# A change to a kernel

A Trainium2 kernel in raw Bass. Each change is traced through the code before it is run; then its result is given, and at the end why.

## The inputs

The reference program's inputs, by name, type and shape:

~~~text
x: float32 [4096, 128]
adj: float32 [4096, 4096]
L0_gnn_W_proj: float32 [128, 128]
L0_gnn_b_proj: float32 [128]
L0_gnn_W_gcn: float32 [128, 128]
L0_gnn_b_gcn: float32 [128]
L0_ffn_Wg: float32 [8, 128]
L0_ffn_bg: float32 [8]
L0_ffn_W1: float32 [8, 512, 128]
L0_ffn_b1: float32 [8, 512]
L0_ffn_W2: float32 [8, 128, 512]
L0_ffn_b2: float32 [8, 128]
~~~

## The kernel

This version passes the check below. Parts that the changes do not touch are left out, as marked.

~~~python
import numpy as np
import concourse.bass as bass
from concourse import mybir
from contextlib import ExitStack
P = 128
# ... lines 6 to 13 stand in the diff
    ALU, ACT, AX = mybir.AluOpType, mybir.ActivationFunctionType, mybir.AxisListType
    N, D = x.shape
    C = N // P
    TOPK = 350
    EPS = 1e-5
    E, H = b2.shape[0], w1.shape[2]
    HB = H // P
    NB = N // IW
    NK = C // CK
    NBUF = 4
    R = 4
    SEG = P // R
    STEPS = 15
    SUB = IW // P
# ... lines 28 to 36 stand in the diff
    AT_ADD, AT_NORM, AT_TURN, AT_COPY, AT_GATE = 2, 4, 4, 6, 6
# ... lines 38 to 43 left out
    NOWHERE = 1 << 20
    xs = nc.dram_tensor("routed_rows", (E * RS + TS, ROW), fp32).ap()
    ys = nc.dram_tensor("expert_rows", (2 * N, D), fp32).ap()
    ctx = ExitStack()
    with ctx:
        ctx.enter_context(nc.allow_low_precision(reason="counts of at most 128 are exact"))
        def sb(name, shape, dt=fp32):
            return ctx.enter_context(nc.sbuf_tensor(name, shape, dt))
        def sem(name):
            return ctx.enter_context(nc.semaphore(name))
        xres = sb("xres", [P, C, D])
        g_sb = sb("g_sb", [P, C, D])
# ... lines 56 to 62 stand in the diff
        aug = sb("aug", [P, 2, 2, SUB, ROW])
        xnt = sb("xnt", [P, IW])
        t_flat = tbuf[:, :, :, :].rearrange("p a b c -> p (a b c)")
        HC = C // 2
        xnorm = [w.bitcast(fp32).rearrange("p (c d) -> p c d", d=D)
                 for w in (w2h[:, :, :, :].rearrange("p e b d -> p (e b d)"),
                           w2l[:, :, :, :].rearrange("p e b d -> p (e b d)"))]
        xnorm_t = feat_t
# ... lines 71 to 91 stand in the diff
        bg_sb = sb("bg_sb", [P, 1])
# ... lines 93 to 101 stand in the diff
        stats = sb("stats", [P, C, 6])
        mean = sb("mean", [P, C])
        var = sb("var", [P, C])
        rstd = sb("rstd", [P, C])
# ... lines 106 to 147 left out
        p1 = sb("p1", [P, SUB])
        dest = sb("dest", [P, 2, C], i32)
        place = sb("place", [P, Q, E])
# ... lines 151 to 170 stand in the diff
        ps_x2, ps_xn = bank[4], bank[5]
        ps_gate = bank[6][:, 0:SUB * E]
# ... lines 173 to 175 left out
        ps_tie = bank[7][:, 8:10]
        ps_flag = bank[7][:, 16:18]
# ... lines 178 to 188 stand in the diff
        s_dve = sem("s_dve")
        s_xn1 = sem("s_xn1")
        s_tr = sem("s_tr")
# ... lines 192 to 194 left out
        s_gp = sem("s_gp")
# ... lines 196 to 216 left out
        s_spare = sem("s_spare")
# ... lines 218 to 233 left out
        class RouteSems:
            def __init__(self, v):
# ... lines 236 to 238 left out
                self.ns = sem("s_ns" + v)
# ... lines 240 to 245 stand in the diff
                self.df = sem("s_df" + v)
# ... lines 247 to 251 left out
                self.scat = [sem(f"s_scat{i}" + v) for i in range(2)]
        early, general = RoundSems("_early"), RoundSems("_general")
        routed, rerouted = RouteSems(""), RouteSems("_again")
        fixed_early = sem("s_fixed_early")
        s_padb = sem("s_padb")
        s_padd = sem("s_padd")
        s_padr = sem("s_padr")
        s_tab = sem("s_tab")
# ... lines 260 to 267 stand in the diff
        s_y = sem("s_y")
        s_yo = sem("s_yo")
        s_sc = [sem(f"s_sc{i}") for i in range(NX)]
        s_yl = [sem(f"s_yl{i}") for i in range(NK)]
        s_sum = sem("s_sum")
        s_out = sem("s_out")
        def fetch_rows(eng, f, r):
            eng.wait_ge(f.ids, r + 1)
            eng.sem_inc(s_spare, 1)
            for q in range(R):
                row = eng.value_load(ids[0:1, q:q + 1], min_val=0, max_val=N - 1)
                eng.dma_start(rowval[q * SEG:(q + 1) * SEG, :], adj_rows[bass.ds(row, 1), :]
# ... lines 280 to 286 stand in the diff
            eng.sem_inc(s_spare, 1)
            return eng.value_load(redo_i[0:1, 0:1], min_val=0, max_val=N)
        def read_rounds(eng):
            eng.wait_ge(s_nr, 1)
            eng.sem_inc(s_spare, 1)
# ... lines 292 to 314 left out
        def _(sp):
# ... lines 316 to 318 left out
            for n in range(NCH):
                if n >= NBUF:
                    sp.wait_ge(s_sq, n - NBUF + 1)
# ... lines 322 to 329 stand in the diff
                sp.dma_start(xres[:, :, :], x.rearrange("(c p) d -> p c d", p=P)).then_inc(s_xre, 16)
# ... lines 331 to 336 left out
                for i in range(2):
                    sp.wait_ge(rerouted.scat[i], NB // 2 * Q * 16)
# ... lines 339 to 376 stand in the diff
                                 ys[k * N + g * IW:k * N + (g + 1) * IW, :].rearrange("(c p) d -> p c d", p=P)
                                 ).then_inc(s_yl[g], 16)
            sp.wait_ge(s_out, NK * 16)
        @block.gpsimd
        def _(pool):
            links = [0]
            def link(ins):
                links[0] += 1
                ins.then_inc(s_pool, 1)
                pool.wait_ge(s_pool, links[0])
# ... lines 387 to 392 stand in the diff
            for i in range(2):
# ... lines 394 to 400 stand in the diff
            link(pool.affine_select(out=same_row[:, :].rearrange("p (r s) -> p r s", r=R),
                                    in_=ones_bf[:, :].rearrange("p (r s) -> p r s", r=R),
                                    compare_op=ALU.is_ge, fill=0.0, base=0, pattern=grid, channel_multiplier=1))
            link(pool.affine_select(out=same_row[:, :].rearrange("p (r s) -> p r s", r=R),
                                    in_=same_row[:, :].rearrange("p (r s) -> p r s", r=R),
                                    compare_op=ALU.is_ge, fill=0.0, base=SEG - 1, pattern=[[SEG, R], [0, SEG]],
                                    channel_multiplier=-1))
            link(pool.tensor_tensor(before_row[:, :], before[:, :], same_row[:, :], ALU.mult))
            pool.iota(rowid[:, :], [[P, C]], base=1, channel_multiplier=1)
# ... lines 410 to 424 stand in the diff
            pool.tensor_copy(base[:, :], base_i[:, :])
# ... lines 426 to 428 left out
            pool.wait_ge(s_small, 80)
            link(pool.tensor_scalar(b2_f[:, :, :], b2_f[:, :, :], WS, 0.0, ALU.mult, ALU.add))
# ... lines 431 to 457 stand in the diff
                pool.wait_ge(rs.ax, i + 1)
                for k in range(2):
                    for cc in range(SUB):
                        pool.indirect_dma_start(
                            xs, bass.IndirectOffsetOnAxis(ap=slots[:, i % 2, k * SUB + cc:k * SUB + cc + 1], axis=0),
                            aug[:, i % 2, k, cc, :], None).then_inc(rs.scat[i % 2], 16)
# ... lines 464 to 470 stand in the diff
                if i:
# ... lines 472 to 489 left out
        def _(dve):
            chain = [s_dve, 0]
            def link(ins):
                chain[1] += 1
                ins.then_inc(chain[0], 1)
                dve.wait_ge(chain[0], chain[1])
# ... lines 496 to 570 left out
            def add_features(i, b, rs, scale=False):
# ... lines 572 to 576 left out
                for cc in range(SUB):
                    last = dve.bn_stats(stats[:, b * SUB + cc, :], xres[:, b * SUB + cc, :])
                if scale:
                    link(last)
# ... lines 581 to 595 stand in the diff
                                  gate_b[:, :].rearrange("p (o e) -> p o e", o=1).to_broadcast([P, SUB, E]), ALU.add
# ... lines 597 to 603 left out
            def choose_second(i, b, rs):
                first_of_max(masked[:, :, :], m2, oh[:, SUB:Q, :]).then_inc(rs.oh, 1)
                dve.tensor_tensor(ex[:, :], m2[:, :], m1[:, :], ALU.subtract).then_inc(rs.df, 1)
            def probabilities(i, b, rs):
                q = i % 2
                for k in range(2):
                    dve.tensor_copy(aug[:, q, k, :, D].bitcast(i32), dest[:, k, b * SUB:(b + 1) * SUB])
# ... lines 611 to 617 stand in the diff
                q = i % 2
# ... lines 619 to 622 left out
                if i >= 2:
                    dve.wait_ge(rs.scat[q], i // 2 * Q * 16)
                dve.tensor_reduce(slots[:, q, :], place[:, :, :], AX.X, ALU.add)
                dve.tensor_tensor(base[:, :], base[:, :], ps_total, ALU.add).then_inc(rs.sl, 1)
                dve.wait_ge(rs.sl, i + 1)
            def counts_out(ib):
                dve.wait_ge(s_pe, (ib + 1) * NK)
                dve.tensor_copy(count[:, ib * SUB:(ib + 1) * SUB], ps_cnt[ib % 2][:, 0:SUB]).then_inc(s_cnt, 1)
            def mark_positive(n):
# ... lines 632 to 635 left out
                dve.tensor_scalar(mark, abuf[:, n % NBUF, :, :].bitcast(i32), 1.0, None, ALU.min).then_inc(s_raw, 1)
                dve.wait_ge(s_raw, n + 1)
# ... lines 638 to 646 stand in the diff
                if n == FIX:
                    dve.wait_ge(s_const, 1)
# ... lines 649 to 651 left out
                    dve.tensor_tensor(key0[:, :], key0[:, :], rowidf[:, 0:SUB], ALU.mult).then_inc(s_key0, 1)
# ... lines 653 to 670 left out
                for i, b in enumerate(ORDER):
                    if n == START[i] + AT_ADD:
# ... lines 673 to 678 stand in the diff
                        choose_second(i, b, routed)
# ... lines 680 to 687 left out
            dve.tensor_reduce(flagged[:, 1:2], flags[:, 0:SUB], AX.X, ALU.add).then_inc(s_flagged, 1)
# ... lines 689 to 693 left out
            with dve.If(redo > 0):
# ... lines 695 to 717 left out
                dve.wait_ge(s_xre, 16)
# ... lines 719 to 724 stand in the diff
                    assign(b, rerouted)
                chain[:] = before_if
            dve.tensor_copy(pad_i[:, :], base[0:1, :]).then_inc(s_padr, 1)
            first = dve.tensor_tensor(tiles[:, :], base[0:1, :], base_i[0:1, :], ALU.subtract)
            link(first)
# ... lines 730 to 738 stand in the diff
            link(dve.tensor_tensor(jump, past,
                                   skip[:, :].rearrange("p (o e) -> p o e", o=1).to_broadcast(TT), ALU.mult))
            link(dve.tensor_reduce(tile_r[:, :], jump, AX.X, ALU.add))
# ... lines 742 to 769 stand in the diff
                link(dve.tensor_tensor(xb, xb, yin[:, g, 0, :, :], ALU.add))
                dve.tensor_tensor(xb, xb, yin[:, g, 1, :, :], ALU.add).then_inc(s_sum, 1)
        @block.scalar
        def _(act):
# ... lines 774 to 810 left out
            def features_out(f, r):
                act.wait_ge(f.fmm, r + 1)
                act.activation(fixrow[0:R, :], ps_fixrow, ACT.Copy).then_inc(f.frow, 1)
            def relu_rows(f, r):
                act.wait_ge(f.ft, r + 1)
                act.activation(fixed[:, :], ps_fixt[:, 0:R], ACT.Relu, bias=bg_sb[:, 0:1]).then_inc(f.fix, 1)
            def copy_norm(i, rs):
                q = i % 2
                act.wait_ge(rs.r2, i + 1)
# ... lines 820 to 827 stand in the diff
                act.activation(ex[:, :], ex[:, :], ACT.Exp).then_inc(rs.ex, 1)
            def feat_out(ib):
                act.wait_ge(s_pe, (ib + 1) * NK)
                act.activation(feat_t[:, ib * IW:(ib + 1) * IW], ps_feat[ib % 2][:, :], ACT.Relu,
                               bias=bg_sb[:, 0:1]).then_inc(s_ev, 1)
# ... lines 833 to 858 left out
            with act.If(redo > 0):
# ... lines 860 to 863 left out
                    relu_rows(general, r)
# ... lines 865 to 899 stand in the diff
            with act.Fori(1, NT // NX) as g:
                ffn_tiles(g, False)
            y_out(NT - 1, NX - 1, (NX - 1) % 2)
            for g in range(NK):
                act.wait_ge(s_sum, g + 1)
                act.dma_start(out[g * IW:(g + 1) * IW, :].rearrange("(c p) d -> p c d", p=P),
                              xres[:, g * CK:(g + 1) * CK, :]).then_inc(s_out, 16)
        @block.tensor
        def _(pe):
            def transposes(src, dst, done):
                for cc in range(CK):
                    last = pe.transpose(dst[:, cc * P:(cc + 1) * P], src(cc), ident[:, :])
                last.then_inc(done, 1)
            pe.wait_ge(s_ident, 1)
            pe.wait_ge(s_w, 64)
            for g in range(NK + 2):
# ... lines 916 to 926 left out
                if g >= 2:
# ... lines 928 to 930 left out
                    for cc in range(CK):
                        last = pe.matmul(ps_feat[g % 2][:, cc * P:(cc + 1) * P],
                                         h2t[:, g % 2, cc * P:(cc + 1) * P], wg_sb[:, :], start=True, stop=True)
# ... lines 934 to 939 stand in the diff
                pe.matmul(ps_ncand, same_row[:, :], ncand[:, :], start=True, stop=True).then_inc(f.tot, 1)
# ... lines 941 to 945 left out
            def turn_rows(f, r):
                pe.wait_ge(f.keep, r + 1)
                pe.transpose(ps_rowt, rowgt[:, :], ident[:, :]).then_inc(f.rt, 1)
            def row_features(f, r, cs=range(C)):
# ... lines 950 to 952 left out
                if cs[-1] == C - 1:
                    last.then_inc(f.fmm, 1)
            def turn_features(f, r):
                pe.wait_ge(f.frow, r + 1)
                pe.transpose(ps_fixt, fixrow[:, :], ident[:, :]).then_inc(f.ft, 1)
# ... lines 958 to 961 left out
            def normal_transpose(i, rs):
# ... lines 963 to 969 stand in the diff
                    pe.wait_ge(rs.sl, i)
                for cc in range(SUB):
                    dst = ps_gate[:, cc * E:(cc + 1) * E]
                    last = pe.matmul(dst, xnt[:, cc * P:(cc + 1) * P], gate_w[:, :], start=True, stop=True)
                last.then_inc(rs.r3, 1)
# ... lines 975 to 985 left out
            for n in range(END):
                if n < NCH:
# ... lines 988 to 997 left out
                    for s in range(SUB):
                        last = pe.matmul(ps_cnt[ib % 2][:, s:s + 1], ind[:, buf, 0, s * P:(s + 1) * P],
# ... lines 1000 to 1005 stand in the diff
                    total_ties(early, 0)
# ... lines 1007 to 1031 left out
            with pe.If(redo > 0):
# ... lines 1033 to 1041 left out
                for b in range(NB):
                    features_back(b, b, rerouted)
# ... lines 1044 to 1098 stand in the diff
def kernel(**inputs):
# ... lines 1100 to 1103 left out
    N = adj.shape[0]
    C = N // P
    w1, w2, b1 = a["L0_ffn_W1"], a["L0_ffn_W2"], a["L0_ffn_b1"]
    E, H, D = w1.shape
# ... lines 1108 to 1129 left out
~~~

## The check

Each version is built for the chip and then run in the instruction-level simulator with its race detector on. The run must end, and the outputs must be finite and agree with the reference within bounds. A version can fail by a data race, a semaphore race, a deadlock, NaN or inf, wrong values, a read of memory that it has not written, or a refusal by the build. The simulator fills memory that was never written with NaN and refuses most reads of bytes that still belong to an earlier tile.

## Change 1, to the kernel above

~~~diff
--- before.py
+++ after.py
@@ -6,8 +6,9 @@
 IW = 512
 CK = 4
 WS = 128.0
+WX = 16.0
 ROW = 130
-TS = 256
+TS = 128
 def gnn_moe_layer(nc, x, adj_tiles, adj_rows, w_proj, b_proj, w_gcn, b_gcn,
                   w_gate, b_gate, w1, b1, w2, b2, out):
     fp32, bf16, fp16, i32 = mybir.dt.float32, mybir.dt.bfloat16, mybir.dt.float16, mybir.dt.int32
@@ -28,9 +29,14 @@
     PIECES = [(0, C // 2), (C // 2, C)]
     Q = 2 * SUB
     RS = N + TS
-    NT = 2 * N // TS + E
-    NX = 8
+    NH = 2 * N // TS + E
+    NT = NH // 2
+    NX = 6
     AHEAD = 2
+    NHA = NH + 2 * AHEAD
+    PW = 512
+    NPC = E * H // PW
+    WAT = [1 + i for i in range(2 * NPC)]
     NCH = NB * NK
     ORDER = list(range(1, NB // 2 + 1)) + [0] + list(range(NB // 2 + 1, NB))
     START = [19, 27, 35, 43, 49, 55, 60, 67]
@@ -56,7 +62,7 @@
         feat_t = sb("feat_t", [P, N])
         w1h, w1l = sb("w1h", [P, E, H], fp16), sb("w1l", [P, E, H], fp16)
         w2h, w2l = sb("w2h", [P, E, HB, D], fp16), sb("w2l", [P, E, HB, D], fp16)
-        wstage = sb("wstage", [P, E * H // 2])
+        wstage = sb("wstage", [P, 4, PW])
         abuf = sb("abuf", [P, NBUF, CK, IW])
         tbuf = sb("tbuf", [P, NBUF, CK, IW])
         ind = sb("ind", [P, NBUF, CK, IW], bf16)
@@ -71,21 +77,22 @@
         h2t = aug[:, :, :, :, :].rearrange("p a b c d -> p (a b c d)")[:, 0:2 * IW].rearrange("p (a i) -> p a i", a=2)
         a_flat = abuf[:, :, :, :].rearrange("p a b c -> p (a b c)")
         xld = a_flat[:, 0:NX * 2 * ROW].rearrange("p (n s w) -> p n s w", n=NX, s=2)
-        ysb = a_flat[:, 2560:2560 + NX * TS].rearrange("p (n s d) -> p n s d", n=NX, s=2)
-        relu = t_flat[:, 0:2 * HB * TS].rearrange("p (q h s) -> p q h s", q=2, h=HB)
+        ysb = a_flat[:, 2560:2560 + NX * 2 * TS].rearrange("p (n s d) -> p n s d", n=NX, s=2)
         yin = t_flat.rearrange("p (g k c d) -> p g k c d", g=NK, k=2, d=D)
-        t_half = t_flat[:, 2 * HB * TS:].bitcast(fp16)
-        hh = t_half[:, 0:2 * HB * TS].rearrange("p (q h s) -> p q h s", q=2, h=HB)
-        hl = t_half[:, 2 * HB * TS:4 * HB * TS].rearrange("p (q h s) -> p q h s", q=2, h=HB)
-        xh = t_half[:, 4 * HB * TS:4 * HB * TS + 2 * TS].rearrange("p (q s) -> p q s", q=2)
-        xl = t_half[:, 4 * HB * TS + 2 * TS:4 * HB * TS + 4 * TS].rearrange("p (q s) -> p q s", q=2)
+        t_half = t_flat[:, 5632:8192].bitcast(fp16)
+        hh = t_half[:, 0:4 * HB * TS].rearrange("p (q h s) -> p q h s", q=2, h=HB)
+        hl = t_half[:, 4 * HB * TS:8 * HB * TS].rearrange("p (q h s) -> p q h s", q=2, h=HB)
+        xhl = t_half[:, 8 * HB * TS:8 * HB * TS + 8 * TS].rearrange("p (q v s) -> p q v s", q=2, v=2)
         ident = sb("ident", [P, P])
+        ident_h = sb("ident_h", [P, P], fp16)
+        fold = sb("fold", [P, P])
+        nrm = sb("nrm", [P, SUB, D])
         ones_f = sb("ones_f", [P, P])
         ones_bf = sb("ones_bf", [P, P], bf16)
         before = sb("before", [P, P], bf16)
         same_row = sb("same_row", [P, P], bf16)
         before_row = sb("before_row", [P, P], bf16)
-        ones_h = sb("ones_h", [2, P], fp16)
+        ones_h = sb("ones_h", [P, P], fp16)
         wp_sb = sb("wp_sb", [P, D])
         wg_sb = sb("wg_sb", [P, D])
         bp_sb = sb("bp_sb", [P, 1])
@@ -93,9 +100,11 @@
         gate_w = sb("gate_w", [P, E])
         gate_b = sb("gate_b", [P, E])
         b1_sb = sb("b1_sb", [P, E * HB])
-        b2_f = sb("b2_f", [2, E, D])
-        b2_h = sb("b2_h", [2, E, D], fp16)
-        b2_hl = sb("b2_hl", [2, E, D], fp16)
+        b1_f = sb("b1_f", [E * HB, P])
+        b1_h = sb("b1_h", [E * HB, 2, P], fp16)
+        b2_f = wstage[0:2, 0:2, :].rearrange("p a w -> p (a w)").rearrange("p (e d) -> p e d", e=E)
+        b2_h = wstage[0:2, 2, :].bitcast(fp16).rearrange("p (e d) -> p e d", e=E)
+        b2_hl = sb("b2_hl", [P, E, D], fp16)
         pidx = sb("pidx", [P, 1], i32)
         is_p1 = sb("is_p1", [2, 1])
         is_p0 = sb("is_p0", [2, 1])
@@ -151,20 +160,20 @@
         slots = sb("slots", [P, 2, Q], i32)
         base = sb("base", [P, E])
         base_i = sb("base_i", [P, E], i32)
-        pad = sb("pad", [P, 2, ROW])
-        tnum_i = sb("tnum_i", [1, NT + AHEAD, E], i32)
-        tnum = sb("tnum", [1, NT + AHEAD, E])
-        table = wstage[0:1, :].rearrange("o (k t e) -> o k t e", e=E, k=2)
-        past = table[:, 0, 0:NT + AHEAD, :]
-        jump = table[:, 1, 0:NT + AHEAD, :]
+        pad = sb("pad", [P, ROW])
+        tnum_i = sb("tnum_i", [1, NHA, E], i32)
+        tnum = sb("tnum", [1, NHA, E])
+        table = wstage[0:1, :, :].rearrange("o (k x) w -> o k (x w)", k=2).rearrange("o k (t e) -> o k t e", e=E)
+        past = table[:, 0, 0:NHA, :]
+        jump = table[:, 1, 0:NHA, :]
         tiles = sb("tiles", [1, E])
         tiles_i = sb("tiles_i", [1, E], i32)
         ends = sb("ends", [1, E])
         skip = sb("skip", [1, E])
-        tile_e = sb("tile_e", [1, NT + AHEAD])
-        tile_ei = sb("tile_ei", [1, NT + AHEAD], i32)
-        tile_r = sb("tile_r", [1, NT + AHEAD])
-        tile_ri = sb("tile_ri", [1, NT + AHEAD], i32)
+        tile_e = sb("tile_e", [1, NHA])
+        tile_ei = sb("tile_ei", [1, NHA], i32)
+        tile_r = sb("tile_r", [1, NHA])
+        tile_ri = sb("tile_ri", [1, NHA], i32)
         pad_i = sb("pad_i", [1, E], i32)
         bank = [ctx.enter_context(nc.psum_tensor(f"bank{i}", [P, 512], fp32)) for i in range(8)]
         ps_feat, ps_cnt = bank[0:2], bank[2:4]
@@ -178,11 +187,18 @@
         ps_rowt = bank[7][:, 128:256]
         ps_fixrow = bank[7][0:R, 256:256 + D]
         ps_fixt = bank[7][:, 384:384 + P]
+        ps_xt = [bank[4 + q][:, 0:2 * TS].bitcast(fp16) for q in range(2)]
         s_x = [sem(f"s_xpiece{i}") for i in range(len(PIECES))]
         s_w = sem("s_w")
         s_small = sem("s_small")
         s_wst = sem("s_wst")
+        s_fold = sem("s_fold")
+        s_whi = sem("s_whi")
         s_split = sem("s_split")
+        s_b1t = sem("s_b1t")
+        s_b1 = sem("s_b1")
+        s_b1row = sem("s_b1row")
+        s_one = sem("s_one")
         s_const = sem("s_const")
         s_ident = sem("s_ident")
         s_pool = sem("s_pool")
@@ -240,6 +256,8 @@
                 self.xn = sem("s_xn" + v)
                 self.r2 = sem("s_r2" + v)
                 self.xt = sem("s_xt" + v)
+                self.hi = sem("s_hi" + v)
+                self.lo = sem("s_lo" + v)
                 self.ax = sem("s_ax" + v)
                 self.r3 = sem("s_r3" + v)
                 self.score = sem("s_score" + v)
@@ -260,8 +278,7 @@
         s_pads = sem("s_pads")
         s_xl = [sem(f"s_xl{i}") for i in range(NX)]
         s_xp = sem("s_xp")
-        s_xh = sem("s_xh")
-        s_xlo = sem("s_xlo")
+        s_xc = sem("s_xc")
         s_h = sem("s_h")
         s_relu = sem("s_relu")
         s_hs = sem("s_hs")
@@ -280,7 +297,7 @@
                               .rearrange("o (s f) -> s (o f)", s=SEG)).then_inc(f.rows, 16)
         def load_experts(nc, eng, g, n):
             return nc.values_load_multi_w_load_instructions(
-                tile_ei[0:1, bass.ds(g * NX, n)], engines=[eng.engine], min_val=0, max_val=E - 1,
+                tile_ei[0:1, bass.ds(g * (2 * NX), n)], engines=[eng.engine], min_val=0, max_val=E - 1,
                 skip_runtime_bounds_check_because="tile_ei is min(count, E - 1) of nonnegative counts")[1]
         def read_redo(eng):
             eng.wait_ge(s_redo, 1)
@@ -322,8 +339,7 @@
                     sp.wait_ge(s_raw, n - NBUF + 1)
                 sp.dma_start(abuf[:, n % NBUF, :, :], adj_tiles[n // NK, n % NK, :, :, :]).then_inc(s_a[n % NBUF], 16)
             sp.wait_ge(s_padb, 1)
-            sp.dma_start(xs[E * RS:E * RS + TS, :].rearrange("(s p) w -> p s w", p=P), pad[:, :, :]
-                         ).then_inc(s_padd, 16)
+            sp.dma_start(xs[E * RS:E * RS + TS, :], pad[:, :]).then_inc(s_padd, 16)
             redo = read_redo(sp)
             with sp.If(redo > 0):
                 sp.wait_ge(routed.xn, NB)
@@ -339,38 +355,31 @@
             sp.wait_ge(s_padr, 1)
             for e in range(E):
                 row = sp.value_load(pad_i[0:1, e:e + 1], min_val=0, max_val=E * RS - TS)
-                sp.dma_start(xs[bass.ds(row, TS), :].rearrange("(s p) w -> p s w", p=P), pad[:, :, :]
-                             ).then_inc(s_pads, 16)
+                sp.dma_start(xs[bass.ds(row, TS), :], pad[:, :]).then_inc(s_pads, 16)
             sp.wait_ge(s_pads, 16 * E)
             sp.wait_ge(s_padd, 16)
             for i in range(2):
                 sp.wait_ge(routed.scat[i], NB // 2 * Q * 16)
             sp.wait_ge(s_tab, 1)
-            def load_tile(t, u, first=False):
-                if not first:
-                    sp.wait_ge(s_sc[u], (t - u) // NX * 32)
-                    sp.sem_inc(s_spare, 1)
-                row = sp.value_load(tile_ri[0:1, bass.ds(t, 1)], min_val=0, max_val=E * RS)
-                sp.dma_start(xld[:, u, :, :], xs[bass.ds(row, TS), :].rearrange("(s p) w -> p s w", p=P)
-                             ).then_inc(s_xl[u], 16)
+            def load_tile(h, u):
+                for v in range(2):
+                    row = sp.value_load(tile_ri[0:1, bass.ds(h + v, 1)], min_val=0, max_val=E * RS)
+                    sp.dma_start(xld[:, u, v, :], xs[bass.ds(row, TS), :]).then_inc(s_xl[u], 16)
             for u in range(NX):
-                load_tile(u, u, first=True)
+                load_tile(2 * u, u)
             with sp.Fori(1, NT // NX) as g:
                 for u in range(NX):
                     sp.wait_ge(s_sc[u], g * 32)
                     sp.sem_inc(s_spare, 1)
-                    row = sp.value_load(tile_ri[0:1, bass.ds(g * NX + u, 1)], min_val=0, max_val=E * RS)
-                    sp.dma_start(xld[:, u, :, :], xs[bass.ds(row, TS), :].rearrange("(s p) w -> p s w", p=P)
-                                 ).then_inc(s_xl[u], 16)
+                    load_tile(g * (2 * NX) + 2 * u, u)
             for u in range(AHEAD):
                 sp.wait_ge(s_sc[u], NT // NX * 32)
-                row = sp.value_load(tile_ri[0:1, NT + u:NT + u + 1], min_val=0, max_val=E * RS)
-                sp.dma_start(xld[:, u, :, :], xs[bass.ds(row, TS), :].rearrange("(s p) w -> p s w", p=P)
-                             ).then_inc(s_xl[u], 16)
+                load_tile(NH + 2 * u, u)
             for u in range(NX):
                 sp.wait_ge(s_sc[u], NT // NX * 32)
-            sp.wait_ge(s_h, (NT + 1) * HB)
-            sp.wait_ge(s_xlo, NT + AHEAD)
+            sp.wait_ge(s_h, (NT + 1) * 2)
+            sp.wait_ge(s_hs, NT * 2)
+            sp.wait_ge(s_xc, NT + AHEAD)
             for g in range(NK):
                 for k in range(2):
                     sp.dma_start(yin[:, g, k, :, :],
@@ -387,6 +396,13 @@
             link(pool.memset(ident[:, :], 0.0))
             pool.affine_select(out=ident[:, :], in_=ident[:, :], compare_op=ALU.not_equal, fill=1.0, base=0,
                                pattern=[[-1, P]], channel_multiplier=1).then_inc(s_ident, 1)
+            pool.wait_ge(s_ident, 1)
+            link(pool.tensor_scalar(fold[:, :], ident[:, :], WX, 0.0, ALU.mult, ALU.add))
+            link(pool.affine_select(out=fold[:, :], in_=fold[:, :], compare_op=ALU.is_ge, fill=-WX, base=P - 2,
+                                    pattern=[[0, P]], channel_multiplier=-1))
+            link(pool.affine_select(out=fold[:, :], in_=fold[:, :], compare_op=ALU.not_equal, fill=0.0,
+                                    base=-2 * (P - 1), pattern=[[1, P]], channel_multiplier=1))
+            pool.tensor_copy(ident_h[:, :], ident[:, :]).then_inc(s_one, 1)
             pool.dma_start(b1_sb[:, :], b1).then_inc(s_small, 16)
             pool.dma_start(gate_w[:, :], w_gate).then_inc(s_small, 16)
             pool.dma_start(gate_b[:, :], b_gate.rearrange("(o e) -> o e", o=1).to_broadcast([P, E])).then_inc(s_small, 16)
@@ -394,7 +410,7 @@
                 pool.dma_start(b2_f[i:i + 1, :, :], b2.rearrange("(o e) d -> o e d", o=1)).then_inc(s_small, 16)
             pool.memset(ones_bf[:, :], 1.0)
             pool.memset(ones_f[:, :], 1.0)
-            link(pool.memset(ones_h[:, :], 1.0))
+            link(pool.memset(ones_h[:, :], WX))
             link(pool.affine_select(out=before[:, :], in_=ones_bf[:, :], compare_op=ALU.is_ge, fill=0.0, base=-1,
                                     pattern=[[1, P]], channel_multiplier=-1))
             grid = [[-SEG, R], [0, SEG]]
@@ -410,15 +426,15 @@
             pool.iota(dest[:, :, :], [[N, 2], [P, C]], base=0, channel_multiplier=1)
             pool.iota(eidx_i[:, :, :], [[0, SUB], [-1, E]], base=E, channel_multiplier=0)
             pool.iota(base_i[:, :], [[RS, E]], base=0, channel_multiplier=0)
-            pool.iota(tnum_i[:, :, :], [[1, NT + AHEAD], [0, E]], base=0, channel_multiplier=0)
+            pool.iota(tnum_i[:, :, :], [[1, NHA], [0, E]], base=0, channel_multiplier=0)
             link(pool.iota(pidx[:, :], [[0, 1]], base=0, channel_multiplier=1))
             for b in range(STEPS):
                 for k in range(4):
                     pool.memset(bits[:, b, k:k + 1], k << (2 * (STEPS - 1 - b)))
-            pool.memset(pad[:, :, :], 0.0)
+            pool.memset(pad[:, :], 0.0)
             pool.memset(fixrow[:, :], 0.0)
             link(pool.memset(ncand[:, :], float(P)))
-            pool.memset(pad[:, :, D:D + 1].bitcast(i32), NOWHERE).then_inc(s_padb, 1)
+            pool.memset(pad[:, D:D + 1].bitcast(i32), NOWHERE).then_inc(s_padb, 1)
             pool.wait_ge(s_padb, 1)
             pool.tensor_copy(eidx[:, :, :], eidx_i[:, :, :])
             pool.tensor_copy(rowidf[:, :], rowid[:, :])
@@ -431,27 +447,26 @@
             link(pool.tensor_copy(b2_h[:, :, :], b2_f[:, :, :]))
             link(pool.tensor_tensor(b2_f[:, :, :], b2_f[:, :, :], b2_h[:, :, :], ALU.subtract))
             link(pool.tensor_scalar(b2_f[:, :, :], b2_f[:, :, :], is_p1[:, 0:1], 0.0, ALU.mult, ALU.add))
-            link(pool.tensor_scalar(b2_hl[:, :, :], b2_h[:, :, :], is_p0[:, 0:1], 0.0, ALU.mult, ALU.add))
-            pool.tensor_tensor(b2_hl[:, :, :], b2_hl[:, :, :], b2_f[:, :, :], ALU.add).then_inc(s_const, 1)
-            def split_weights():
-                halves = 0
-                for src, hi, lo in ((w1.rearrange("p e h -> p (e h)"), w1h[:, :, :].rearrange("p e h -> p (e h)"),
-                                     w1l[:, :, :].rearrange("p e h -> p (e h)")),
-                                    (w2.rearrange("p e b d -> p (e b d)"),
-                                     w2h[:, :, :, :].rearrange("p e b d -> p (e b d)"),
-                                     w2l[:, :, :, :].rearrange("p e b d -> p (e b d)"))):
-                    for half in range(2):
-                        cols = slice(half * E * H // 2, (half + 1) * E * H // 2)
-                        if halves:
-                            pool.wait_ge(s_split, halves)
-                        pool.dma_start(wstage[:, :], src[:, cols]).then_inc(s_wst, 16)
-                        halves += 1
-                        if halves == 3:
-                            pool.wait_ge(s_tr, NK)
-                        pool.wait_ge(s_wst, halves * 16)
-                        link(pool.tensor_scalar(wstage[:, :], wstage[:, :], WS, 0.0, ALU.mult, ALU.add))
-                        link(pool.tensor_copy(hi[:, cols], wstage[:, :]))
-                        pool.tensor_tensor(lo[:, cols], wstage[:, :], hi[:, cols], ALU.subtract).then_inc(s_split, 1)
+            link(pool.memset(b2_hl[:, :, :], 0.0))
+            link(pool.tensor_scalar(b2_hl[0:2, :, :], b2_h[:, :, :], is_p0[:, 0:1], 0.0, ALU.mult, ALU.add))
+            pool.tensor_tensor(b2_hl[0:2, :, :], b2_hl[0:2, :, :], b2_f[:, :, :], ALU.add).then_inc(s_const, 1)
+            w_in = [w1.rearrange("p e h -> p (e h)"), w2.rearrange("p e b d -> p (e b d)")]
+            def load_weights(i):
+                if i >= 4:
+                    pool.wait_ge(s_split, i - 3)
+                pool.dma_start(wstage[:, i % 4, :], w_in[i // NPC][:, i % NPC * PW:(i % NPC + 1) * PW]
+                               ).then_inc(s_wst, 16)
+            def unit_column():
+                pool.wait_ge(s_gp, NK)
+                row = aug[:, :, :, :, 0:D].bitcast(fp16)
+                pool.memset(row[:, :, :, :, 2 * D - 1:2 * D], 0.0)
+                pool.memset(row[:, :, :, :, D - 1:D], 1.0).then_inc(s_one, 1)
+            def bias_row():
+                pool.wait_ge(s_b1, 2)
+                pool.wait_ge(s_split, NPC)
+                for v, dst in enumerate((w1h, w1l)):
+                    pool.dma_start(dst[P - 1:P, :, :].rearrange("o e (b p) -> o (e b) p", p=P),
+                                   b1_h[:, v, :].rearrange("(o r) p -> o r p", o=1)).then_inc(s_b1row, 16)
             def scatter(i, rs):
                 pool.wait_ge(rs.sl, i + 1)
                 pool.wait_ge(rs.meta, i + 1)
@@ -464,7 +479,13 @@
             def scale(i, b, rs):
                 pool.wait_ge(rs.st, i + 1)
                 norm_scale(pool, link, b * SUB, SUB).then_inc(rs.ns, 1)
-            split_weights()
+            pool.wait_ge(s_const, 1)
+            for i in range(2 * NPC):
+                load_weights(i)
+                if i == 0:
+                    unit_column()
+                if i == NPC + 4:
+                    bias_row()
             for i, b in enumerate(ORDER):
                 if i < NB - 1:
                     scale(i, b, routed)
@@ -581,15 +602,27 @@
                     last = norm_scale(dve, link, b * SUB, SUB)
                 last.then_inc(rs.ns if scale else rs.st, 1)
             def normalise(i, b, rs):
+                dve.wait_ge(rs.ns, i + 1)
+                if i:
+                    dve.wait_ge(rs.r2, i)
+                    dve.wait_ge(rs.lo, i)
+                for cc in range(SUB):
+                    c = b * SUB + cc
+                    last = dve.tensor_scalar(nrm[:, cc, :], xres[:, c, :], mean[:, c:c + 1],
+                                             rstd[:, c:c + 1], ALU.subtract, ALU.mult)
+                last.then_inc(rs.xn, 1)
+            def cut_rows(i, rs):
                 q = i % 2
-                dve.wait_ge(rs.ns, i + 1)
                 if i >= 2:
                     dve.wait_ge(rs.scat[q], i // 2 * Q * 16)
-                for cc in range(SUB):
-                    c = b * SUB + cc
-                    last = dve.tensor_scalar(aug[:, q, 0, cc, 0:D], xres[:, c, :], mean[:, c:c + 1],
-                                             rstd[:, c:c + 1], ALU.subtract, ALU.mult)
-                last.then_inc(rs.xn, 1)
+                if i == 0:
+                    dve.wait_ge(s_one, 2)
+                dve.wait_ge(rs.xn, i + 1)
+                row = aug[:, q, 0, :, 0:D].bitcast(fp16)
+                dve.tensor_copy(row[:, :, 0:D - 1], nrm[:, :, 0:D - 1]).then_inc(rs.hi, 1)
+                dve.wait_ge(rs.hi, i + 1)
+                dve.tensor_tensor(row[:, :, D:2 * D - 1], nrm[:, :, 0:D - 1], row[:, :, 0:D - 1], ALU.subtract
+                                  ).then_inc(rs.lo, 1)
             def choose(i, b, rs):
                 dve.wait_ge(rs.r3, i + 1)
                 dve.tensor_tensor(scores[:, :, :], ps_gate.rearrange("p (c e) -> p c e", e=E),
@@ -611,7 +644,7 @@
                 dve.wait_ge(rs.ex, i + 1)
                 link(dve.tensor_scalar(p1[:, :], ex[:, :], 1.0, None, ALU.add))
                 link(dve.reciprocal(p1[:, :], p1[:, :]))
-                link(dve.tensor_scalar(p1[:, :], p1[:, :], 1.0 / WS, None, ALU.mult))
+                link(dve.tensor_scalar(p1[:, :], p1[:, :], 1.0 / (WS * WX), None, ALU.mult))
                 dve.tensor_copy(aug[:, q, 0, :, D + 1], p1[:, :])
                 dve.tensor_tensor(aug[:, q, 1, :, D + 1], ex[:, :], p1[:, :], ALU.mult).then_inc(rs.meta, 1)
             def assign(i, rs):
@@ -638,9 +671,37 @@
                 dve.tensor_tensor(mark[:, 0:2, :], mark[:, 0:2, :], mark[:, 2:4, :], ALU.add).then_inc(s_half, 1)
                 dve.wait_ge(s_half, n + 1)
                 dve.tensor_tensor(mark[:, 0, :], mark[:, 0, :], mark[:, 1, :], ALU.add).then_inc(s_ind, 1)
+            def split_piece(i):
+                j = i % NPC
+                hi = [w1h[:, j, :], w2h[:, j, :, :].rearrange("p b d -> p (b d)")][i // NPC]
+                lo = [w1l[:, j, :], w2l[:, j, :, :].rearrange("p b d -> p (b d)")][i // NPC]
+                if i < NPC:
+                    dve.wait_ge(s_fold, i + 1)
+                    dve.tensor_copy(hi, bank[4 + i % 2][:, :]).then_inc(s_whi, 1)
+                    dve.wait_ge(s_whi, i + 1)
+                    dve.tensor_tensor(lo, bank[4 + i % 2][:, :], hi, ALU.subtract).then_inc(s_split, 1)
+                else:
+                    dve.wait_ge(s_wst, (i + 1) * 16)
+                    src = wstage[:, i % 4, :]
+                    if i == NPC:
+                        dve.wait_ge(s_tr, NK)
+                    dve.tensor_scalar(hi, src, WS, None, ALU.mult).then_inc(s_whi, 1)
+                    dve.wait_ge(s_whi, i + 1)
+                    dve.scalar_tensor_tensor(lo, src, WS, hi, ALU.mult, ALU.subtract).then_inc(s_split, 1)
+            def split_bias():
+                dve.wait_ge(s_b1t, 1)
+                link(dve.tensor_scalar(b1_f[:, :], bank[7][0:E * HB, 0:P], WX, None, ALU.mult))
+                dve.tensor_copy(b1_h[:, 0, :], b1_f[:, :]).then_inc(s_b1, 1)
+                dve.wait_ge(s_b1, 1)
+                dve.tensor_tensor(b1_h[:, 1, :], b1_f[:, :], b1_h[:, 0, :], ALU.subtract).then_inc(s_b1, 1)
             for n in range(END):
                 if n < NCH:
                     mark_positive(n)
+                for i in range(2 * NPC):
+                    if n == WAT[i]:
+                        split_piece(i)
+                if n == 2:
+                    split_bias()
                 if n >= NK and n % NK == OUT:
                     if n // NK <= NB:
                         counts_out(n // NK - 1)
@@ -673,6 +734,7 @@
                         add_features(i, b, routed, scale=(i == NB - 1))
                     if n == START[i] + AT_NORM:
                         normalise(i, b, routed)
+                        cut_rows(i, routed)
                     if n == START[i] + AT_CHOOSE:
                         choose(i, b, routed)
                     if n == START[i] + AT_SECOND:
@@ -719,6 +781,7 @@
                 for b in range(NB):
                     add_features(b, b, rerouted, scale=True)
                     normalise(b, b, rerouted)
+                    cut_rows(b, rerouted)
                     choose(b, b, rerouted)
                     choose_second(b, b, rerouted)
                     probabilities(b, b, rerouted)
@@ -730,9 +793,8 @@
             link(dve.tensor_scalar(tiles_i[:, :], tiles[:, :], 1.0 / TS, 0.5 - 0.5 / TS, ALU.mult, ALU.add))
             link(dve.tensor_copy(tiles[:, :], tiles_i[:, :]))
             link(dve.tensor_tensor_scan(ends[:, :], ones_f[0:1, 0:E], tiles[:, :], 0.0, ALU.mult, ALU.add))
-            dve.wait_ge(s_split, 4)
             link(dve.tensor_scalar(skip[:, :], tiles[:, :], -float(TS), float(RS), ALU.mult, ALU.add))
-            TT = [1, NT + AHEAD, E]
+            TT = [1, NHA, E]
             link(dve.tensor_tensor(past, tnum[:, :, :],
                                    ends[:, :].rearrange("p (o e) -> p o e", o=1).to_broadcast(TT), ALU.is_ge))
             link(dve.tensor_reduce(tile_e[:, :], past, AX.X, ALU.add))
@@ -742,28 +804,27 @@
             link(dve.scalar_tensor_tensor(tile_r[:, :], tnum[:, :, 0], float(TS), tile_r[:, :], ALU.mult, ALU.add))
             dve.tensor_scalar(tile_ei[:, :], tile_e[:, :], float(E - 1), None, ALU.min)
             dve.tensor_scalar(tile_ri[:, :], tile_r[:, :], float(E * RS), None, ALU.min).then_inc(s_tab, 1)
-            def cut_x(t, q, fresh=False):
-                dve.wait_ge(s_xh, t + 1)
-                dve.tensor_tensor(xl[:, q, :], bank[4 + q][:, 0:TS], xh[:, q, :], ALU.subtract).then_inc(s_xlo, 1)
-            def cut_h(t, q, fresh=False):
+            def copy_x(t, q, fresh=False):
+                dve.wait_ge(s_xp, t + 1)
                 if not fresh:
-                    dve.wait_ge(s_y, t - 1)
+                    dve.wait_ge(s_h, (t - 1) * 2)
+                dve.tensor_copy(xhl[:, q, :, :].rearrange("p v s -> p (v s)"), ps_xt[q]).then_inc(s_xc, 1)
+            def cut_h(t, q):
                 for half in range(2):
-                    hb = slice(half * HB // 2, (half + 1) * HB // 2)
-                    dve.wait_ge(s_relu, t * HB + (half + 1) * HB // 2)
-                    dve.tensor_copy(hh[:, q, hb, :], relu[:, q, hb, :]).then_inc(s_hs, 1)
-                    dve.wait_ge(s_hs, t * 4 + half * 2 + 1)
-                    dve.tensor_tensor(hl[:, q, hb, :], relu[:, q, hb, :], hh[:, q, hb, :], ALU.subtract
-                                      ).then_inc(s_hs, 1)
-            cut_x(0, 0)
-            cut_x(1, 1)
+                    hb = slice(half * 2, half * 2 + 2)
+                    dve.wait_ge(s_relu, t * 2 + half + 1)
+                    dve.scalar_tensor_tensor(hl[:, q, hb, :].rearrange("p h s -> p (h s)"), bank[2 * q + half][:, :],
+                                             0.0, hh[:, q, hb, :].rearrange("p h s -> p (h s)"),
+                                             ALU.max, ALU.subtract).then_inc(s_hs, 1)
+            copy_x(0, 0, fresh=True)
+            copy_x(1, 1, fresh=True)
             for t in range(2):
-                cut_h(t, t, fresh=True)
-                cut_x(t + 2, t)
+                cut_h(t, t)
+                copy_x(t + 2, t)
             with dve.Fori(1, NT // 2) as g:
                 for u in range(2):
                     cut_h(g * 2 + u, u)
-                    cut_x(g * 2 + u + 2, u)
+                    copy_x(g * 2 + u + 2, u)
             for g in range(NK):
                 xb = xres[:, g * CK:(g + 1) * CK, :]
                 dve.wait_ge(s_yl[g], 32)
@@ -820,8 +881,7 @@
                 if i:
                     act.wait_ge(rs.r3, i)
                 act.activation(xnt[:, :], ps_xn[:, :], ACT.Copy).then_inc(rs.xt, 1)
-                if i >= 2:
-                    act.wait_ge(rs.scat[q], i // 2 * Q * 16)
+                act.wait_ge(rs.lo, i + 1)
                 act.activation(aug[:, q, 1, :, 0:D], aug[:, q, 0, :, 0:D], ACT.Copy).then_inc(rs.ax, 1)
             def exp_diff(i, rs):
                 act.wait_ge(rs.df, i + 1)
@@ -865,35 +925,23 @@
                 for b in range(NB):
                     copy_norm(b, rerouted)
                     exp_diff(b, rerouted)
-            def upper_x(t, q, fresh=False):
-                act.wait_ge(s_xp, t + 1)
+            def relu_h(t, q, fresh=False):
                 if not fresh:
-                    act.wait_ge(s_h, (t - 1) * HB)
-                act.activation(xh[:, q, :], bank[4 + q][:, 0:TS], ACT.Copy).then_inc(s_xh, 1)
-            def relu_h(t, q, e, fresh=False):
-                if not fresh:
-                    act.wait_ge(s_hs, (t - 1) * 4)
-                for hb in range(HB):
-                    if hb % 2 == 0:
-                        act.wait_ge(s_h, t * HB + hb + 2)
-                    act.activation(relu[:, q, hb, :], bank[2 * q + hb // 2][:, hb % 2 * TS:(hb % 2 + 1) * TS],
-                                   ACT.Relu, bias=b1_sb[:, bass.ds(e * HB + hb, 1)], scale=1.0 / WS
-                                   ).then_inc(s_relu, 1)
+                    act.wait_ge(s_y, t - 1)
+                for half in range(2):
+                    act.wait_ge(s_h, t * 2 + half + 1)
+                    act.activation(hh[:, q, half * 2:half * 2 + 2, :].rearrange("p h s -> p (h s)"),
+                                   bank[2 * q + half][:, :], ACT.Relu).then_inc(s_relu, 1)
             def y_out(t, u, q):
                 act.wait_ge(s_y, t + 1)
                 for s in range(2):
                     last = act.activation(ysb[:, u, s, :], bank[6 + q][:, s * D:(s + 1) * D], ACT.Copy,
                                           scale=xld[:, u, s, D + 1:D + 2])
                 last.then_inc(s_yo, 1)
-            act.wait_ge(s_tab, 1)
-            upper_x(0, 0, fresh=True)
-            upper_x(1, 1, fresh=True)
             def ffn_tiles(g, first):
-                experts = load_experts(nc, act, g, NX)
                 for u in range(NX):
                     t = g * NX + u
-                    relu_h(t, u % 2, experts[u], fresh=first and u < 2)
-                    upper_x(t + 2, u % 2)
+                    relu_h(t, u % 2, fresh=first and u < 2)
                     if not (first and u == 0):
                         y_out(t - 1, (u - 1) % NX, (u - 1) % 2)
             ffn_tiles(0, True)
@@ -934,6 +982,7 @@
                     last.then_inc(s_gp, 1)
             pe.wait_ge(s_g, NK)
             pe.wait_ge(s_const, 1)
+            pe.wait_ge(s_one, 1)
             TOTS = STEPS + 1
             def total_candidates(f, r, b):
                 pe.wait_ge(f.part, r * TOTS + b + 1)
@@ -963,7 +1012,7 @@
                 pe.wait_ge(rs.xn, i + 1)
                 if i:
                     pe.wait_ge(rs.xt, i)
-                transposes(lambda cc: aug[:, i % 2, 0, cc, 0:D], ps_xn, rs.r2)
+                transposes(lambda cc: nrm[:, cc, :], ps_xn, rs.r2)
             def gate(i, rs):
                 pe.wait_ge(rs.xt, i + 1)
                 if i:
@@ -1000,6 +1049,16 @@
                                          ones_bf[:, 0:1], start=(k == 0 and s == 0), stop=(k == NK - 1),
                                          skip_group_check=True)
                     last.then_inc(s_pe, 1)
+                if n == 1:
+                    pe.wait_ge(s_small, 80)
+                    pe.transpose(bank[7][0:E * HB, 0:P], b1_sb[:, :], ident[:, :]).then_inc(s_b1t, 1)
+                for i in range(NPC):
+                    if n == WAT[i] - 1:
+                        pe.wait_ge(s_wst, (i + 1) * 16)
+                        if i >= 2:
+                            pe.wait_ge(s_split, i - 1)
+                        pe.matmul(bank[4 + i % 2][:, :], fold[:, :], wstage[:, i % 4, :], start=True, stop=True
+                                  ).then_inc(s_fold, 1)
                 if STEP0 <= n + 1 < TIE:
                     total_candidates(early, 0, n + 1 - STEP0)
                 if n + 1 == TIE:
@@ -1044,55 +1103,62 @@
                     normal_transpose(b, rerouted)
                     gate(b, rerouted)
                     places(b, rerouted)
-            pe.wait_ge(s_split, 4)
+            pe.wait_ge(s_split, 2 * NPC)
+            pe.wait_ge(s_b1row, 32)
             pe.wait_ge(s_tab, 1)
             def turn_x(t, u, fresh=False, round_=0):
-                pe.wait_ge(s_xl[u], round_ * 16 + 16)
+                pe.wait_ge(s_xl[u], round_ * 32 + 32)
                 if not fresh:
-                    pe.wait_ge(s_xlo, t - 1)
-                for s in range(2):
-                    last = pe.transpose(bank[4 + u % 2][:, s * P:(s + 1) * P], xld[:, u, s, 0:D], ident[:, :])
+                    pe.wait_ge(s_xc, t - 1)
+                for v in range(2):
+                    for s in range(2):
+                        last = pe.transpose(ps_xt[u % 2][:, (v * 2 + s) * P:(v * 2 + s + 1) * P],
+                                            xld[:, u, s, 0:D].bitcast(fp16)[:, v * D:(v + 1) * D], ident_h[:, :])
                 last.then_inc(s_xp, 1)
-            def layer1(t, q, e, fresh=False):
-                pe.wait_ge(s_xlo, t + 1)
+            def layer1(t, q, es, fresh=False):
+                pe.wait_ge(s_xc, t + 1)
                 for hb in range(HB):
                     if not fresh and hb % 2 == 0:
-                        pe.wait_ge(s_relu, (t - 2) * HB + hb + 2)
-                    dst = bank[2 * q + hb // 2][:, hb % 2 * TS:(hb % 2 + 1) * TS]
-                    hi = w1h[:, bass.ds(e, 1), hb * P:(hb + 1) * P].rearrange("p o h -> p (o h)")
-                    lo = w1l[:, bass.ds(e, 1), hb * P:(hb + 1) * P].rearrange("p o h -> p (o h)")
-                    pe.matmul(dst, hi, xh[:, q, :], start=True, stop=False)
-                    pe.matmul(dst, hi, xl[:, q, :], start=False, stop=False)
-                    pe.matmul(dst, lo, xh[:, q, :], start=False, stop=True).then_inc(s_h, 1)
-            def layer2(t, q, e, fresh=False):
+                        pe.wait_ge(s_hs, (t - 2) * 2 + hb // 2 + 1)
+                    for s, e in enumerate(es):
+                        dst = bank[2 * q + hb // 2][:, hb % 2 * 2 * TS + s * TS:hb % 2 * 2 * TS + (s + 1) * TS]
+                        hi = w1h[:, bass.ds(e, 1), hb * P:(hb + 1) * P].rearrange("p o h -> p (o h)")
+                        lo = w1l[:, bass.ds(e, 1), hb * P:(hb + 1) * P].rearrange("p o h -> p (o h)")
+                        xh, xl = xhl[:, q, 0, s * TS:(s + 1) * TS], xhl[:, q, 1, s * TS:(s + 1) * TS]
+                        pe.matmul(dst, hi, xh, start=True, stop=False)
+                        pe.matmul(dst, hi, xl, start=False, stop=False)
+                        last = pe.matmul(dst, lo, xh, start=False, stop=True)
+                    if hb % 2:
+                        last.then_inc(s_h, 1)
+            def layer2(t, q, es, fresh=False):
                 if not fresh:
                     pe.wait_ge(s_yo, t - 1)
+                for s, e in enumerate(es):
+                    pe.matmul(bank[6 + q][:, s * D:(s + 1) * D], ones_h[:, :],
+                              b2_hl[:, bass.ds(e, 1), :].rearrange("p o d -> p (o d)"),
+                              start=(s == 0), stop=False, skip_group_check=True)
                 for hb in range(HB):
                     if hb % 2 == 0:
-                        pe.wait_ge(s_hs, t * 4 + hb + 2)
-                    hi = w2h[:, bass.ds(e, 1), hb, :].rearrange("p o d -> p (o d)")
-                    lo = w2l[:, bass.ds(e, 1), hb, :].rearrange("p o d -> p (o d)")
-                    for s in range(2):
+                        pe.wait_ge(s_hs, t * 2 + hb // 2 + 1)
+                    for s, e in enumerate(es):
+                        hi = w2h[:, bass.ds(e, 1), hb, :].rearrange("p o d -> p (o d)")
+                        lo = w2l[:, bass.ds(e, 1), hb, :].rearrange("p o d -> p (o d)")
                         dst = bank[6 + q][:, s * D:(s + 1) * D]
                         hs, ls = hh[:, q, hb, s * P:(s + 1) * P], hl[:, q, hb, s * P:(s + 1) * P]
-                        pe.matmul(dst, hs, hi, start=(hb == 0 and s == 0), stop=False, skip_group_check=True)
+                        pe.matmul(dst, hs, hi, start=False, stop=False, skip_group_check=True)
                         pe.matmul(dst, hs, lo, start=False, stop=False, skip_group_check=True)
-                        pe.matmul(dst, ls, hi, start=False, stop=False, skip_group_check=True)
-                for s in range(2):
-                    last = pe.matmul(bank[6 + q][:, s * D:(s + 1) * D], ones_h[:, :],
-                                     b2_hl[:, bass.ds(e, 1), :].rearrange("p o d -> p (o d)"),
-                                     start=False, stop=True, skip_group_check=True)
+                        last = pe.matmul(dst, ls, hi, start=False, stop=(hb == HB - 1), skip_group_check=True)
                 last.then_inc(s_y, 1)
             turn_x(0, 0, fresh=True)
             turn_x(1, 1, fresh=True)
-            layer1(0, 0, pe.value_load(tile_ei[0:1, 0:1], min_val=0, max_val=E - 1), fresh=True)
+            layer1(0, 0, load_experts(nc, pe, 0, 2), fresh=True)
             def ffn_tiles(g, first):
-                experts = load_experts(nc, pe, g, NX + 1)
+                es = load_experts(nc, pe, g, 2 * NX + 2)
                 for u in range(NX):
                     t = g * NX + u
                     turn_x(t + 2, (u + 2) % NX, round_=g + (u + 2) // NX)
-                    layer1(t + 1, (u + 1) % 2, experts[u + 1], fresh=first and u < 1)
-                    layer2(t, u % 2, experts[u], fresh=first and u < 2)
+                    layer1(t + 1, (u + 1) % 2, es[2 * u + 2:2 * u + 4], fresh=first and u < 1)
+                    layer2(t, u % 2, es[2 * u:2 * u + 2], fresh=first and u < 2)
             ffn_tiles(0, True)
             with pe.Fori(1, NT // NX) as g:
                 ffn_tiles(g, False)
~~~

### Trace

1. Hunks in order.
 - Constants: TS 128, WX, NH/NT/NX/NHA, PW, NPC, WAT.
 - wstage becomes [P,4,PW]. ysb, hh, hl and xhl are laid anew over abuf and tbuf; the fp32 relu buffer goes.
 - New: ident_h, fold, nrm, b1_f, b1_h. ones_h and b2_hl take P partitions; b2_f and b2_h alias wstage.
 - pad, tnum and tile_* are resized; ps_xt views banks 4 and 5 as fp16.
 - New semaphores: s_fold, s_whi, s_b1t, s_b1, s_b1row, s_one, hi, lo, s_xc.
 - sync: load_tile issues two half-tile DMAs. GpSimd: fold, unit_column, bias_row and load_weights replace split_weights.
 - Vector: nrm, cut_rows, split_piece, split_bias, copy_x, cut_h. Scalar: relu_h; upper_x removed. Tensor: fold matmuls, b1 transpose, fp16 turn_x, per-half experts.

2. Sizes. Eight START entries and IW=512 give NB=8, N=4096, C=32, NK=8. The relu split `half * 2` over HB implies HB=4, H=512; b2_f filling 1024 columns with D=128 implies E=8. Then NH=64+8=72, NT=36, NT//NX=6, NHA=76, NPC=8. The table holds 1024/8=128 entries per half, enough for 76. The last load_tile reads index 72+2+1=75; the last load_experts reads 60..73. Both are inside.

3. Aliases. t_half has 2560*2=5120 fp16: hh 0..2047, hl 2048..4095, xhl 4096..5119. xld ends at column 1560 and ysb spans 2560..4095. ps_xt holds 512 fp16, four 128-column transposes. These close. SBUF growth roughly cancels (b2_f and b2_h leave, 6144 bytes; nrm, fold, the bias buffers and larger tables arrive), so no sum is needed.

4. Is the fold arithmetic right? `fill=-WX, base=P - 2` sets row 127 to -16; the second select zeroes the corner. `fold.T @ w1` gives 16(w[j]-w[127]) for j<127 and 0 for row 127. Normalised rows sum to zero, so x[127] can be eliminated. Column 127 of hi becomes 1.0 by unit_column, and bias_row puts 16*b1 in row 127. Layer 2 carries 128*16, b2 carries WS and ones_h carries WX; p1 divides by `WS * WX`. Values agree.

5. Do the wstage aliases collide? b2 is finished with `then_inc(s_const, 1)` and GpSimd runs `pool.wait_ge(s_const, 1)` before load_weights(0). Closed. The removed `dve.wait_ge(s_split, 4)` guarded the table: all 16 pieces are now finished by Vector itself by n=16, with the PE reads behind s_fold, so table writes come after them.

6. Weight pipeline, deadlock question. PE at n=0 waits s_wst 16 and makes fold 0; Vector at n=1 waits s_fold 1. PE at n=2 waits s_split 1, posted by Vector at n=1. load_weights(4) waits s_split 1, load 15 waits s_split 12. unit_column waits s_gp NK, posted in the PE's preceding loop. bias_row at i=12 waits s_split 8, below the 9 already waited for. No cycle appears.

7. Weight pipeline, completion question: which DMA does each s_wst wait mean? The writer is `pool.dma_start(wstage[:, i % 4, :], ...).then_inc(s_wst, 16)`, with only `if i >= 4: pool.wait_ge(s_split, i - 3)` before it. Thus i=0 goes out, unit_column waits on s_gp, then i=1, 2 and 3 go out with no wait between them. All four can be in flight on one semaphore. The reader for piece 1 is `pe.wait_ge(s_wst, 32)`. With piece 0 complete, s_wst=16; 8 engine increments from DMA 1 and 8 from DMA 2 give 32 while part of slot 1 has not landed. The matmul then reads `wstage[:, 1, :]`.

8. Does queue order save it? All are GpSimd-issued. The Trainium skill's page "DMA: Bandwidth & Descriptors" says the 16 engines finish independently, an intermediate count does not tell which bytes landed, and two in-flight DMAs sharing a semaphore can satisfy the earlier wait; it asks for one semaphore per in-flight slot. Nothing else orders slot 1 against the PE. The later wait `dve.wait_ge(s_wst, (i + 1) * 16)` for w2 pieces has the same fault: at i=8, load 9 needs only s_split 6, so it may be in flight too. The removed code issued one load, waited `halves * 16`, and only after s_split issued the next. The fault stands: a wait that different increments can meet.

9. Other shared DMA semaphores. s_xl[u] gets two DMAs per round and the wait is `round_ * 32 + 32`, the full total; the next round waits `s_sc[u]` at g*32, which follows use. s_b1row is waited at its full 32. Both close.

10. cut_rows. nrm reuse waits rs.r2 and rs.lo of the previous block. aug reuse waits rs.scat for i>=2. The early h2t alias ends behind s_gp, through `dve.wait_ge(s_one, 2)`. Scalar's copy waits rs.lo, which follows the scat wait. Closed.

11. FFN, t=2, q=0: copy_x waits s_xp 3 and s_h 2, so layer 1 of tile 0 has released xhl. layer1(2) waits s_hs 1 then 2. relu_h waits s_y 1, which frees hh and also hl, because cut_h waits s_relu. layer2 waits s_yo 1. Scalar and Vector share a bank read only in order, by s_relu. Last trips: s_h=(36+1)*2=74, s_hs=72, s_xc=2+2+34=38=NT+AHEAD, as sync requires before yin. Closed.

12. New operands: the fp16 transposes have fp16 input, identity and output; scalar_tensor_tensor has one PSUM tensor input; fold outputs fill one bank. No refusal is found. The bank 7 traffic around STEP0 and the earlier use of banks 4 and 5 are left out and carry no weight.

13. Weighing: arithmetic, aliases and FFN counts close. The one fault met is s_wst at the first folded pieces, on the main path of every run. The waits stand at intermediate totals of several unordered DMAs, so the forecast is a semaphore race reported there; the accompanying data race on wstage follows from it.

Verdict before the run: it fails with a semaphore race (chance of passing: 17 in 100).

### Result

The version was refused by the build.

~~~text
AssertionError: Cannot rearrange SBTensorHandle or PSumTensorHandle across different partitions
  line 1193, in kernel: gnn_moe_layer(nc, *args, res)
  line 389, in gnn_moe_layer: @block.gpsimd
  line 488, in _: bias_row()
  line 469, in bias_row: b1_h[:, v, :].rearrange("(o r) p -> o r p", o=1)).then_inc(s_b1row, 16)
~~~

## Trying a fix

The build stops in `bias_row`, at `b1_h[:, v, :].rearrange("(o r) p -> o r p", o=1)`. `b1_h` is `[E * HB, 2, P]`, so the slice has 32 partitions of 128 values. The pattern turns that partition dim into a leading dim of 1 and a free dim of 32. An SBUF operand takes its partitions from dim 0 alone, so the view is refused. The change set this off by adding `bias_row`. A repair has to put 32 partition rows into row 127 of `w1h` and of `w1l`, with no SBUF view that regroups partitions. DRAM has no partitions: each half can be stored row by row there and read back as one `[1, E, H]` row. This keeps four DMAs where direct copies of one row each would take 64. The destination view kept its partition dim. No other printed SBUF or PSUM rearrange regroups partitions.

~~~diff
--- before.py
+++ after.py
@@ -51,4 +51,5 @@
     xs = nc.dram_tensor("routed_rows", (E * RS + TS, ROW), fp32).ap()
     ys = nc.dram_tensor("expert_rows", (2 * N, D), fp32).ap()
+    b1_rows = nc.dram_tensor("b1_rows", (2, E * HB, P), fp16).ap()
     ctx = ExitStack()
     with ctx:
@@ -465,7 +466,11 @@
                 pool.wait_ge(s_b1, 2)
                 pool.wait_ge(s_split, NPC)
+                for v in range(2):
+                    pool.dma_start(b1_rows[v, :, :], b1_h[:, v, :]).then_inc(s_b1row, 16)
+                pool.wait_ge(s_b1row, 32)
                 for v, dst in enumerate((w1h, w1l)):
-                    pool.dma_start(dst[P - 1:P, :, :].rearrange("o e (b p) -> o (e b) p", p=P),
-                                   b1_h[:, v, :].rearrange("(o r) p -> o r p", o=1)).then_inc(s_b1row, 16)
+                    pool.dma_start(dst[P - 1:P, :, :],
+                                   b1_rows[v:v + 1, :, :].rearrange("o (e b) p -> o e (b p)", b=HB)
+                                   ).then_inc(s_b1row, 16)
             def scatter(i, rs):
                 pool.wait_ge(rs.sl, i + 1)
@@ -1105,5 +1110,5 @@
                     places(b, rerouted)
             pe.wait_ge(s_split, 2 * NPC)
-            pe.wait_ge(s_b1row, 32)
+            pe.wait_ge(s_b1row, 64)
             pe.wait_ge(s_tab, 1)
             def turn_x(t, u, fresh=False, round_=0):
~~~

Both stores keep 32 partitions, and the reads regroup DRAM dims only. GpSimd waits for the full 32 before reading back, and the PE waits for 64, the total of all four DMAs, so neither wait rests on a partial count. No SBUF is added. The build can then reach the Vector, Scalar and Tensor blocks, which may refuse something else. The `s_wst` fault of trace step 7 is untouched and most likely shows as a semaphore race, so passing is unlikely. Chance of passing: 14 in 100.

The patched version failed with a semaphore race.

~~~text
SemaphoreRace: PE (I-5730) waits for semaphore $104 s_wst >= 16, which can be met by Pool (I-1100) (incremented it to 16) and also by Pool (I-1106) (incremented it to 64): on hardware the wait may pass after either.
~~~

### A second try, on top of the first

The refusal of `bias_row` is gone, so the first cause was right; the run now shows the fault it hid, which trace step 7 found. `s_wst` at 16 is the PE's wait before the fold of piece 0, and 64 is the total once pieces 0 to 3 are out. `load_weights` holds back only from `i = 4` on, and the wait on `s_gp` before piece 1 does not order it behind the PE's wait. The shared count is what the change's `load_weights` brought in. A repair can tie each wait to its own piece. One semaphore per slot of `wstage` does: piece `i` raises slot `i % 4` to `(i // 4 + 1) * 16`, and piece `i + 4` is issued only after `s_split` reaches `i + 1`, hence after the wait for piece `i`. Waiting after every load would leave only one load in flight at a time. The PE and Vector waits are both mended.

~~~diff
--- before.py
+++ after.py
@@ -193,5 +193,5 @@
         s_w = sem("s_w")
         s_small = sem("s_small")
-        s_wst = sem("s_wst")
+        s_wst = [sem(f"s_wst{i}") for i in range(4)]
         s_fold = sem("s_fold")
         s_whi = sem("s_whi")
@@ -457,5 +457,5 @@
                     pool.wait_ge(s_split, i - 3)
                 pool.dma_start(wstage[:, i % 4, :], w_in[i // NPC][:, i % NPC * PW:(i % NPC + 1) * PW]
-                               ).then_inc(s_wst, 16)
+                               ).then_inc(s_wst[i % 4], 16)
             def unit_column():
                 pool.wait_ge(s_gp, NK)
@@ -687,5 +687,5 @@
                     dve.tensor_tensor(lo, bank[4 + i % 2][:, :], hi, ALU.subtract).then_inc(s_split, 1)
                 else:
-                    dve.wait_ge(s_wst, (i + 1) * 16)
+                    dve.wait_ge(s_wst[i % 4], (i // 4 + 1) * 16)
                     src = wstage[:, i % 4, :]
                     if i == NPC:
@@ -1060,5 +1060,5 @@
                 for i in range(NPC):
                     if n == WAT[i] - 1:
-                        pe.wait_ge(s_wst, (i + 1) * 16)
+                        pe.wait_ge(s_wst[i % 4], (i // 4 + 1) * 16)
                         if i >= 2:
                             pe.wait_ge(s_split, i - 1)
~~~

Each slot now has at most one load in flight. Pieces 0, 4, 8 and 12 take slot 0 to 16, 32, 48 and 64, and each wait asks for its own piece's total; the other slots count alike. Three more semaphores are needed and no SBUF. The order of issue is unchanged, so no new cycle arises. What stays open is a later fault that the race hid, in left-out uses of banks 4, 5 and 7 or in the values. Chance of passing: 60 in 100.

The patched version passed the check.

The last run confirms both patches together: the build accepts `bias_row` and no race is reported; the patched version was not run on a chip. The patch cures both faults and keeps the four slots of `wstage`. It gives up the direct copy: two stores into `b1_rows` come first, and GpSimd waits for them before it issues pieces 13 to 15. One-partition copies from `b1_h[r:r + 1, v, :]` would avoid that, at 64 DMAs.

## Why change 1 failed

The rule that decides the refusal comes from the Trainium skill's page "SBUF — State Buffer": an operand takes its partitions from dim 0 of its access pattern alone, and a later dim only steps along the same partition. The page "DMA: Bandwidth & Descriptors" says the same of a DMA's SBUF side. Before the change no copy gathered the values of `b1` from many partitions into one row: `relu_h` took them from `b1_sb` as a per-partition bias operand, so no such view was formed.

The second fault has its own rule. An increment that a `wait_ge` did not count is safe if it is ordered after the wait, or after the increments that the wait counted. The loads of pieces 1 to 3 were ordered after neither. Before the change, `split_weights` protected the count: it waited for `halves * 16` on GpSimd itself and issued the next load only after `s_split`, so one load was in flight at a time.

On a chip. The build refuses this version, so no program exists and nothing reaches a chip.

The trace in hindsight. Step 12 went wrong: "No refusal is found." It tested the transposes, the vector operand and the fold matmuls, but never the new DMA source in `bias_row`. Step 4 took that copy at its meaning, "bias_row puts 16*b1 in row 127", without checking its pattern.

Steps 7 and 8 hold, and the first try's run bears them out: once the build passed, the race on `s_wst` was reported. The patched version, with one semaphore for each slot, passes. Step 13 named that race as the only fault met and forecast it as the result; the forecast was wrong for the failing version, because the refusal comes before any wait can run.

Step 6's "waits s_split 8, below the 9 already waited for" recounts correctly: load 12 waits for 9.

To carry over. When a change adds a `rearrange` of an SBUF or PSUM tensor, as source or destination of a DMA or of an engine instruction, write down which dim holds the partitions and check that the pattern leaves that dim whole and first, before any question of ordering.
